# A change to a kernel

A Trainium2 kernel in Tile. Each change is traced through the code before it is run; then its result is given, and at the end why.

## The inputs

From the reference program:

~~~python
kernel_name = 'mk_prb_d2_jaxref_r4_485b62'
~~~

The reference program's inputs, by name, type and shape:

~~~text
L0_attn_hidden_states: float32 [4, 512, 512]
L0_attn_Wq: float32 [512, 2048]
L0_attn_bq: float32 [2048]
L0_attn_Wcmp: float32 [512, 1]
L0_attn_bcmp: float32 [1]
L0_attn_Wk: float32 [512, 128]
L0_attn_bk: float32 [128]
L0_attn_Wv: float32 [512, 128]
L0_attn_bv: float32 [128]
L0_attn_Wlk: float32 [512, 2048]
L0_attn_blk: float32 [2048]
L0_attn_Wlv: float32 [512, 2048]
L0_attn_blv: float32 [2048]
L0_attn_qn_w: float32 [128]
L0_attn_kn_w: float32 [128]
L0_attn_Wo: float32 [2048, 512]
L0_attn_bo: float32 [512]
L0_ffn_Wr: float32 [512, 8]
L0_ffn_We: float32 [8, 512, 512]
L0_ffn_be: float32 [8, 512]
L1_attn_wq_w: float32 [512, 512]
L1_attn_wq_b: float32 [512]
L1_attn_wk_w: float32 [512, 512]
L1_attn_wk_b: float32 [512]
L1_attn_wv_w: float32 [512, 512]
L1_attn_wv_b: float32 [512]
L1_attn_wo_w: float32 [512, 512]
L1_attn_wo_b: float32 [512]
L1_ffn_router_w: float32 [512, 8]
L1_ffn_router_b: float32 [8]
L1_ffn_expert_w: float32 [8, 512, 512]
L1_ffn_expert_b: float32 [8, 512]
L1_ffn_proj_w: float32 [512, 512]
L1_ffn_proj_b: float32 [512]
L1_ffn_norm_w: float32 [512]
~~~

## The kernel

This version passes the check below.

~~~python
import math
from contextlib import ExitStack
import numpy as np
import concourse.bass as bass
import concourse.tile as tile
from concourse import mybir
from concourse.bass import ds, ts
from concourse.masks import make_identity
from concourse._compat import with_exitstack
F32 = mybir.dt.float32
AF = mybir.ActivationFunctionType
ALU = mybir.AluOpType
AX = mybir.AxisListType
PSUM = bass.MemoryType.PSUM
P = 128
B, S, HID = 4, 512, 512
T = B * S
NT = T // P
TC = S // P
KC = HID // P
NH, D = 16, 128
RATIO = 4
C = S // RATIO
E = 8
NH1, D1 = 16, 32
HG = 2
NEG = -1e30
SCALE0 = 1.0 / math.sqrt(D)
SCALE1 = 1.0 / math.sqrt(D1)
@with_exitstack
def two_layers(ctx: ExitStack, tc: tile.TileContext, a: dict, out: bass.AP):
    nc = tc.nc
    V, G, A, PE = nc.vector, nc.gpsimd, nc.scalar, nc.tensor
    const = ctx.enter_context(tc.tile_pool(name="const", bufs=1))
    keep = ctx.enter_context(tc.tile_pool(name="keep", bufs=1))
    small = ctx.enter_context(tc.tile_pool(name="small", bufs=3))
    ps = ctx.enter_context(tc.tile_pool(name="ps", bufs=2, space=PSUM))
    layer0 = ctx.enter_context(ExitStack())
    const0 = layer0.enter_context(tc.tile_pool(name="const0", bufs=1))
    def psum(tag, name):
        return ps.tile([P, 512], F32, tag=tag, name=name, bufs={"mm": 2, "sc": 3, "tr": 2, "cx": 1}[tag])
    def load_const(name, shape, src):
        t = const0.tile(shape, F32, tag=name, name=name)
        nc.scalar.dma_start(out=t, in_=src)
        return t
    acc = keep.tile([P, NT, HID], F32, tag="acc", name="acc")
    xnT = keep.tile([P, KC, T], F32, tag="xnT", name="xnT")
    x_v = a["x"].rearrange("(n p) h -> p n h", p=P)
    for n in range(NT):
        nc.sync.dma_start(out=acc[:, n, :], in_=x_v[:, n, :])
    ident = const.tile([P, P], F32, tag="ident", name="ident")
    make_identity(nc, ident)
    nhalf = const.tile([P, 8], F32, tag="nhalf", name="nhalf")
    G.memset(nhalf, -0.5)
    ones_row = const.tile([1, P], F32, tag="ones_row", name="ones_row")
    G.memset(ones_row, 1.0)
    wr = load_const("wr", [P, KC, E], a["Wr"])
    wcmp = load_const("wcmp", [P, KC], a["Wcmp"])
    bcmp = load_const("bcmp", [1, 1], a["bcmp"])
    wk = load_const("wk", [P, KC, D], a["Wk"].rearrange("(k p) d -> p k d", p=P))
    wv = load_const("wv", [P, KC, D], a["Wv"].rearrange("(k p) d -> p k d", p=P))
    bkv = const0.tile([P, 2, D], F32, tag="bkv", name="bkv")
    nc.scalar.dma_start(out=bkv[:, 0, :], in_=a["bk"].partition_broadcast(P))
    nc.scalar.dma_start(out=bkv[:, 1, :], in_=a["bv"].partition_broadcast(P))
    eidx = const.tile([P, E], F32, tag="eidx", name="eidx")
    nc.scalar.dma_start(out=eidx, in_=a["c_eidx"])
    cmask = load_const("cmask", [P, TC, C], a["c_cmask"])
    lmask = load_const("lmask", [P, 2, P], a["c_lmask"])
    cos = load_const("cos", [P, TC + 1, D], a["c_cos"])
    sin = load_const("sin", [P, TC + 1, D // 2], a["c_sin"])
    nw = const0.tile([P, 2, D], F32, tag="nw", name="nw")
    nc.scalar.dma_start(out=nw[:, 0, :], in_=a["qn_w"].partition_broadcast(P))
    nc.scalar.dma_start(out=nw[:, 1, :], in_=a["kn_w"].partition_broadcast(P))
    beo = const0.tile([E + 1, HID], F32, tag="beo", name="beo")
    nc.scalar.dma_start(out=beo[0:E, :], in_=a["be"])
    nc.scalar.dma_start(out=beo[E : E + 1, :], in_=a["bo"].unsqueeze(0))
    t1 = const0.tile([P, TC + 1, 2, D], F32, tag="t1", name="t1")
    t2 = const0.tile([P, TC + 1, 2, D // 2], F32, tag="t2", name="t2")
    for w in range(2):
        G.tensor_tensor(
            t1[:, :, w, :], cos, nw[:, w, :].unsqueeze(1).to_broadcast([P, TC + 1, D]), ALU.mult
        )
        for half, other in ((0, 1), (1, 0)):
            G.tensor_tensor(
                t2[:, :, w, ts(half, 32)],
                sin[:, :, ts(half, 32)],
                nw[:, w, ts(other, 32)].unsqueeze(1).to_broadcast([P, TC + 1, 32]),
                ALU.mult,
            )
    def rsqrt(out_, in_, mul, add, n):
        G.tensor_scalar(out_, in_, mul, add, ALU.mult, ALU.add)
        G.tensor_tensor(out_, out_, nhalf[:, 0:n], ALU.pow)
    def layernorm(n, pool, stats):
        st = small.tile([P, 6], F32, tag="st", name=f"st_{n}")
        V.bn_stats(st, acc[:, n, :])
        V.bn_aggr(stats[:, n, :], st)
        rsqrt(stats[:, n, 1:2], stats[:, n, 1:2], 1.0, 1e-5, 1)
        xn = pool.tile([P, HID], F32, tag="xn", name=f"xn_{n}")
        V.tensor_scalar(xn, acc[:, n, :], stats[:, n, 0:1], stats[:, n, 1:2], ALU.subtract, ALU.mult)
        tr = psum("tr", f"trx_{n}")
        for k in range(KC):
            PE.transpose(tr[:, ts(k, P)], xn[:, ts(k, P)], ident)
        A.copy(xnT[:, :, ts(n, P)], tr.rearrange("p (k t) -> p k t", k=KC))
    def route(w_sb, bias, gates, pool, name):
        lp = psum("mm", f"lp_{name}")
        for n in range(NT):
            for k in range(KC):
                PE.matmul(
                    lp[:, ts(n, E)], lhsT=xnT[:, k, ts(n, P)], rhs=w_sb[:, k, :],
                    start=(k == 0), stop=(k == KC - 1),
                )
        lp3 = lp[:, 0 : NT * E].rearrange("p (n e) -> p n e", e=E)
        full = [P, NT, E]
        lg = pool.tile(full, F32, tag="lg", name=f"lg_{name}")
        if bias is None:
            V.tensor_copy(lg, lp3)
        else:
            V.tensor_tensor(lg, lp3, bias.unsqueeze(1).to_broadcast(full), ALU.add)
        m, oh = [], []
        for i in range(2):
            mi = pool.tile([P, NT], F32, tag=f"m{i}", name=f"m{i}_{name}")
            V.tensor_reduce(mi, lg, AX.X, ALU.max)
            key = pool.tile(full, F32, tag="key", name=f"key{i}_{name}")
            V.tensor_tensor(key, lg, mi.unsqueeze(2).to_broadcast(full), ALU.is_equal)
            V.tensor_tensor(key, key, eidx.unsqueeze(1).to_broadcast(full), ALU.mult)
            km = pool.tile([P, NT], F32, tag="km", name=f"km{i}_{name}")
            V.tensor_reduce(km, key, AX.X, ALU.max)
            o = pool.tile(full, F32, tag=f"oh{i}", name=f"oh{i}_{name}")
            V.tensor_tensor(o, key, km.unsqueeze(2).to_broadcast(full), ALU.is_equal)
            if i == 0:
                V.scalar_tensor_tensor(
                    lg.rearrange("p n e -> p (n e)"), o.rearrange("p n e -> p (n e)"), -3e38,
                    lg.rearrange("p n e -> p (n e)"), ALU.mult, ALU.add,
                )
            m.append(mi)
            oh.append(o)
        e2 = pool.tile([P, NT], F32, tag="e2", name=f"e2_{name}")
        V.tensor_tensor(e2, m[1], m[0], ALU.subtract)
        A.activation(e2, e2, AF.Exp)
        g1 = pool.tile([P, NT], F32, tag="g1", name=f"g1_{name}")
        V.tensor_scalar(g1, e2, 1.0, None, ALU.add)
        V.reciprocal(g1, g1)
        V.tensor_tensor(e2, e2, g1, ALU.mult)
        V.tensor_tensor(oh[0], oh[0], g1.unsqueeze(2).to_broadcast(full), ALU.mult)
        V.tensor_tensor(oh[1], oh[1], e2.unsqueeze(2).to_broadcast(full), ALU.mult)
        V.tensor_tensor(gates, oh[0], oh[1], ALU.add)
    stats0 = const0.tile([P, NT, 2], F32, tag="stats", name="stats0")
    ckT = const0.tile([P, B, C], F32, tag="ckT", name="ckT")
    cv = const0.tile([P, B, D], F32, tag="cv", name="cv")
    wpool = layer0.enter_context(tc.tile_pool(name="wattn", bufs=2))
    def load_group(g):
        cols = slice(g * HG * D, (g + 1) * HG * D)
        ws, bs = [], []
        bqk = wpool.tile([P, 2, HG * D], F32, tag="bqk", name=f"bqk_{g}")
        bvg = wpool.tile([P, HG * D], F32, tag="bvg", name=f"bvg_{g}")
        for i, nm in enumerate(("Wq", "Wlk", "Wlv")):
            w = wpool.tile([P, KC, HG * D], F32, tag=nm, name=f"{nm}_{g}")
            nc.sync.dma_start(out=w, in_=a[nm][:, cols].rearrange("(k p) c -> p k c", p=P))
            ws.append(w)
            bsrc = a[("bq", "blk", "blv")[i]][cols].partition_broadcast(P)
            nc.sync.dma_start(out=bqk[:, i, :] if i < 2 else bvg, in_=bsrc)
        wo = wpool.tile([P, HG, HID], F32, tag="Wo", name=f"Wo_{g}")
        nc.sync.dma_start(out=wo, in_=a["Wo"][cols, :].rearrange("(h p) c -> p h c", p=P))
        return ws, bqk, bvg, wo
    groups = {0: load_group(0)}
    def rope(qb, tt1, tt2, n, inner, pool, name):
        sq = pool.tile([P, n, D], F32, tag="sq", name=f"sq_{name}")
        A.activation(sq, qb, AF.Square)
        ss = small.tile([P, n], F32, tag="ss", name=f"ss_{name}")
        V.tensor_reduce(ss, sq, AX.X, ALU.add)
        rsqrt(ss, ss, 1.0 / D, 1e-6, n)
        r1 = pool.tile([P, n, D], F32, tag="r1", name=f"r1_{name}")
        r2 = pool.tile([P, n, D // 2], F32, tag="r2", name=f"r2_{name}")
        G.tensor_tensor(inner(r1), inner(qb), tt1, ALU.mult)
        V.tensor_tensor(inner(r2[:, :, 0:32]), inner(qb[:, :, 32:64]), tt2[0], ALU.mult)
        V.tensor_tensor(inner(r2[:, :, 32:64]), inner(qb[:, :, 0:32]), tt2[1], ALU.mult)
        V.tensor_tensor(r1[:, :, 0:64], r1[:, :, 0:64], r2, ALU.add)
        G.tensor_tensor(r1, r1, ss.unsqueeze(2).to_broadcast([P, n, D]), ALU.mult)
        return r1
    def compress(b, pool):
        wps = psum("sc", f"wps_{b}")
        for k in range(KC):
            PE.matmul(wps[0:1, :], lhsT=wcmp[:, k : k + 1], rhs=xnT[:, k, ts(b, S)],
                      start=(k == 0), stop=(k == KC - 1))
        w1 = pool.tile([1, C, RATIO], F32, tag="w1", name=f"w1_{b}")
        V.tensor_scalar(w1, wps[0:1, :].rearrange("p (c r) -> p c r", r=RATIO), bcmp[:, 0:1], None, ALU.add)
        mx = pool.tile([1, C], F32, tag="wmx", name=f"wmx_{b}")
        V.tensor_reduce(mx, w1, AX.X, ALU.max)
        full = [1, C, RATIO]
        V.tensor_tensor(w1, w1, mx.unsqueeze(2).to_broadcast(full), ALU.subtract)
        A.activation(w1, w1, AF.Exp)
        V.tensor_reduce(mx, w1, AX.X, ALU.add)
        V.reciprocal(mx, mx)
        V.tensor_tensor(w1, w1, mx.unsqueeze(2).to_broadcast(full), ALU.mult)
        wB = psum("sc", f"wB_{b}")
        PE.matmul(wB, lhsT=ones_row, rhs=w1.rearrange("p c r -> p (c r)"), start=True, stop=True)
        entT = pool.tile([P, KC, C], F32, tag="entT", name=f"entT_{b}")
        for k in range(KC):
            prod = pool.tile([P, C, RATIO], F32, tag="prod", name=f"prod_{b}_{k}")
            V.tensor_tensor(prod.rearrange("p c r -> p (c r)"), xnT[:, k, ts(b, S)], wB, ALU.mult)
            V.tensor_reduce(entT[:, k, :], prod, AX.X, ALU.add)
        kv = psum("sc", f"kv_{b}")
        for i, w in enumerate((wk, wv)):
            for k in range(KC):
                PE.matmul(kv[:, ts(i, D)], lhsT=entT[:, k, :], rhs=w[:, k, :],
                          start=(k == 0), stop=(k == KC - 1))
        V.tensor_tensor(cv[:, b, :], kv[:, ts(1, D)], bkv[:, 1, :], ALU.add)
        ck = pool.tile([P, 1, D], F32, tag="ck", name=f"ck_{b}")
        V.tensor_tensor(ck[:, 0, :], kv[:, ts(0, D)], bkv[:, 0, :], ALU.add)
        r = rope(ck, t1[:, TC, 1:2, :], (t2[:, TC, 1:2, 0:32], t2[:, TC, 1:2, 32:64]), 1,
                 lambda t: t, pool, f"ck_{b}")
        tr = psum("tr", f"trck_{b}")
        PE.transpose(tr[:, 0:C], r[:, 0, :], ident)
        A.copy(ckT[:, b, :], tr[:, 0:C])
    with tc.tile_pool(name="ffn0", bufs=2) as fp:
        def load_expert(e):
            w = fp.tile([P, KC, HID], F32, tag="we", name=f"we_{e}", bufs=3)
            nc.sync.dma_start(out=w, in_=a["We"][e].rearrange("(k p) f -> p k f", p=P))
            return w
        we = {0: load_expert(0), 1: load_expert(1)}
        for n in range(NT):
            layernorm(n, fp, stats0)
        gates = fp.tile([P, NT, E + 1], F32, tag="gates", name="gates0", bufs=1)
        V.memset(gates[:, :, E : E + 1], 1.0)
        route(wr, None, gates[:, :, 0:E], fp, "r0")
        for n in range(NT):
            gt = psum("sc", f"gt_{n}")
            PE.matmul(gt[0 : E + 1, 0:P], lhsT=gates[:, n, :], rhs=ident, start=True, stop=True)
            gT = fp.tile([E + 1, P], F32, tag="gT", name=f"gT_{n}")
            A.copy(gT, gt[0 : E + 1, 0:P])
            bp = psum("mm", f"bp_{n}")
            PE.matmul(bp, lhsT=gT, rhs=beo, start=True, stop=True)
            V.tensor_tensor(acc[:, n, :], acc[:, n, :], bp, ALU.add)
        for e in range(E):
            if e + 2 < E:
                we[e + 2] = load_expert(e + 2)
            w = we.pop(e)
            for n in range(NT):
                hp = psum("mm" if n % 2 else "sc", f"hp_{e}_{n}")
                for k in range(KC):
                    PE.matmul(hp, lhsT=xnT[:, k, ts(n, P)], rhs=w[:, k, :],
                              start=(k == 0), stop=(k == KC - 1))
                V.scalar_tensor_tensor(acc[:, n, :], hp, gates[:, n, e : e + 1], acc[:, n, :],
                                       ALU.mult, ALU.add)
            if e < B:
                compress(e, fp)
    with tc.tile_pool(name="qkv", bufs=2) as qp, tc.tile_pool(name="att0", bufs=2) as wk0:
        def project(g, b):
            (w_q, w_k, w_v), bqk, bvg, _ = groups[g]
            qkT = qp.tile([P, 2 * HG, S], F32, tag="qkT", name=f"qkT_{g}_{b}")
            lv = qp.tile([P, TC, HG * D], F32, tag="lv", name=f"lv_{g}_{b}")
            todo = []
            def piece(t):
                nm = f"{g}_{b}_{t}"
                cols = ds(b * S + t * P, P)
                pq = psum("mm", f"pq_{nm}")
                for i, w in enumerate((w_q, w_k)):
                    for k in range(KC):
                        PE.matmul(pq[:, ts(i, HG * D)], lhsT=xnT[:, k, cols], rhs=w[:, k, :],
                                  start=(k == 0), stop=(k == KC - 1))
                qb = wk0.tile([P, 2 * HG, D], F32, tag="qb", name=f"qb_{nm}")
                V.tensor_tensor(qb.rearrange("p h d -> p (h d)"), pq,
                                bqk.rearrange("p w c -> p (w c)"), ALU.add)
                pv = psum("mm", f"pv_{nm}")
                for k in range(KC):
                    PE.matmul(pv[:, 0 : HG * D], lhsT=xnT[:, k, cols], rhs=w_v[:, k, :],
                              start=(k == 0), stop=(k == KC - 1))
                V.tensor_tensor(lv[:, t, :], pv[:, 0 : HG * D], bvg, ALU.add)
                r = rope(
                    qb, t1[:, t].unsqueeze(2).to_broadcast([P, 2, HG, D]),
                    [t2[:, t, :, ts(i, 32)].unsqueeze(2).to_broadcast([P, 2, HG, 32]) for i in range(2)],
                    2 * HG, lambda x: x.rearrange("p (w h) d -> p w h d", w=2), wk0, nm,
                )
                def back():
                    tr = psum("tr", f"trq_{nm}")
                    for h in range(2 * HG):
                        PE.transpose(tr[:, ts(h, P)], r[:, h, :], ident)
                    A.copy(qkT[:, :, ts(t, P)], tr.rearrange("p (h t) -> p h t", h=2 * HG))
                return back
            return qkT, lv, piece
        def scores(g, b, h, qkT):
            nm = f"{g}_{b}_{h}"
            sp = psum("sc", f"sp_{nm}")
            for t in range(TC):
                PE.matmul(sp[:, ts(t, C)], lhsT=qkT[:, h, ts(t, P)], rhs=ckT[:, b, :],
                          start=True, stop=True)
            s = wk0.tile([P, TC, C], F32, tag="s", name=f"s_{nm}")
            V.tensor_tensor(s, sp.rearrange("p (t c) -> p t c", c=C), cmask, ALU.add)
            lps = [psum("sc", f"lp{i}_{nm}") for i in range(2)]
            for t in range(TC):
                lo = P if t == 0 else 0
                first = max(t - 1, 0)
                PE.matmul(lps[t // 2][:, ds((t % 2) * 256 + lo, 256 - lo)], lhsT=qkT[:, h, ts(t, P)],
                          rhs=qkT[:, HG + h, first * P : (t + 1) * P], start=True, stop=True)
            lm = small.tile([P, 2, TC], F32, tag="lm", name=f"lm_{nm}")
            l = wk0.tile([P, TC, 2 * P], F32, tag="l", name=f"l_{nm}")
            for t in range(TC):
                lo = P if t == 0 else 0
                V.tensor_tensor_reduce(
                    l[:, t, lo:], lps[t // 2][:, ds((t % 2) * 256 + lo, 256 - lo)],
                    lmask.rearrange("p w j -> p (w j)")[:, lo:], 1.0, -3e38, ALU.add, ALU.max,
                    lm[:, 1, t : t + 1],
                )
            top = small.tile([P, TC, 8], F32, tag="top", name=f"top_{nm}")
            rep = wk0.tile([P, TC, C], F32, tag="rep", name=f"rep_{nm}")
            for t in range(TC):
                V.max(top[:, t, :], s[:, t, :])
                V.match_replace(rep[:, t, :], top[:, t, :], s[:, t, :], NEG)
            V.tensor_copy(lm[:, 0, :], top[:, :, 0])
            V.tensor_scalar(lm, lm, -SCALE0, 1e20, ALU.mult, ALU.min)
            V.tensor_tensor(rep, s, rep, ALU.not_equal)
            sums = small.tile([P, 2, TC], F32, tag="sums", name=f"sums_{nm}")
            for t in range(TC):
                A.activation(s[:, t, :], s[:, t, :], AF.Exp, bias=lm[:, 0, t : t + 1], scale=SCALE0)
            for t in range(TC):
                lo = P if t == 0 else 0
                A.activation(l[:, t, lo:], l[:, t, lo:], AF.Exp, bias=lm[:, 1, t : t + 1],
                             scale=SCALE0, accum_out=sums[:, 1, t : t + 1])
            G.tensor_tensor(s, s, rep, ALU.mult)
            V.tensor_reduce(sums[:, 0, :], s, AX.X, ALU.add)
            V.tensor_scalar(sums, sums, 1e-9, None, ALU.max)
            V.reciprocal(sums, sums)
            V.tensor_scalar(sums, sums, 0.5, None, ALU.mult)
            G.tensor_tensor(s, s, sums[:, 0, :].unsqueeze(2).to_broadcast([P, TC, C]), ALU.mult)
            for t in range(TC):
                lo = P if t == 0 else 0
                V.tensor_scalar(l[:, t, lo:], l[:, t, lo:], sums[:, 1, t : t + 1], None, ALU.mult)
            return s, l
        def turn(g, b, h, s, l):
            nm = f"{g}_{b}_{h}"
            tr = psum("tr", f"trs_{nm}")
            for t in range(TC):
                PE.transpose(tr[:, ts(t, P)], s[:, t, :], ident)
            sT = wk0.tile([P, S], F32, tag="sT", name=f"sT_{nm}")
            A.copy(sT, tr)
            lT = wk0.tile([P, TC, 2 * P], F32, tag="lT", name=f"lT_{nm}")
            for half in range(2):
                tr = psum("tr", f"trl{half}_{nm}")
                n = 512 if half == 0 else 384
                for t in (2 * half, 2 * half + 1):
                    at = (t % 2) * 256
                    PE.transpose(tr[:, ds(at, P)], l[:, t, P:], ident)
                    if t + 1 < TC:
                        PE.transpose(tr[:, ds(at + P, P)], l[:, t + 1, 0:P], ident)
                dst = lT.rearrange("p t q -> p (t q)")[:, ds(half * 512, n)]
                (A.copy if half else V.tensor_copy)(dst, tr[:, 0:n])
            return sT, lT
        def context(g, b, h, sT, lT, lv, cT):
            cx = psum("cx", f"cx_{g}_{b}_{h}")
            PE.matmul(cx, lhsT=cv[:, b, :], rhs=sT, start=True, stop=False)
            for t in range(TC):
                n = 256 if t + 1 < TC else 128
                PE.matmul(cx[:, ds(t * P, n)], lhsT=lv[:, t, ts(h, D)], rhs=lT[:, t, 0:n],
                          start=False, stop=(t == TC - 1))
            A.copy(cT[:, h, :], cx)
        def output(g, b, cT):
            wo = groups[g][3]
            for t in range(TC):
                op = psum("mm", f"op_{g}_{b}_{t}")
                for h in range(HG):
                    PE.matmul(op, lhsT=cT[:, h, ts(t, P)], rhs=wo[:, h, :],
                              start=(h == 0), stop=(h == HG - 1))
                n = b * TC + t
                V.tensor_tensor(acc[:, n, :], acc[:, n, :], op, ALU.add)
        steps = [(g, b) for g in range(NH // HG) for b in range(B)]
        qkT, lv, piece = project(*steps[0])
        for t in range(TC):
            piece(t)()
        for i, (g, b) in enumerate(steps):
            if b == 0 and g + 1 < NH // HG:
                groups[g + 1] = load_group(g + 1)
            nxt = project(*steps[i + 1]) if i + 1 < len(steps) else None
            cT = qp.tile([P, HG, S], F32, tag="cT", name=f"cT_{g}_{b}")
            w0 = scores(g, b, 0, qkT)
            backs = [nxt[2](0)] if nxt else []
            w1_ = scores(g, b, 1, qkT)
            if nxt:
                backs.append(nxt[2](1))
            t0 = turn(g, b, 0, *w0)
            for f in backs:
                f()
            backs = [nxt[2](2)] if nxt else []
            context(g, b, 0, *t0, lv, cT)
            t1_ = turn(g, b, 1, *w1_)
            if nxt:
                backs.append(nxt[2](3))
            context(g, b, 1, *t1_, lv, cT)
            for f in backs:
                f()
            output(g, b, cT)
            if nxt:
                qkT, lv, piece = nxt
    layer0.close()
    w1p = ctx.enter_context(tc.tile_pool(name="w1", bufs=1))
    rw = w1p.tile([P, KC, E], F32, tag="rw", name="rw")
    nc.scalar.dma_start(out=rw, in_=a["rw"])
    rb = w1p.tile([P, E], F32, tag="rb", name="rb")
    nc.scalar.dma_start(out=rb, in_=a["rb"].partition_broadcast(P))
    eb = w1p.tile([P, E, KC], F32, tag="eb", name="eb")
    nc.scalar.dma_start(out=eb, in_=a["eb"])
    rows = {}
    for nm in ("pb", "nw1", "wo_b", "wv_b"):
        rows[nm] = w1p.tile([P, HID], F32, tag=nm, name=nm)
        nc.scalar.dma_start(out=rows[nm], in_=a[nm].partition_broadcast(P))
    qkb = w1p.tile([P, 2, KC], F32, tag="qkb", name="qkb")
    nc.scalar.dma_start(out=qkb, in_=a["qkb"])
    stats1 = w1p.tile([P, NT, 2], F32, tag="stats1", name="stats1")
    wa = {}
    with tc.tile_pool(name="ffn1", bufs=2) as fp:
        def load_expert1(e):
            w = fp.tile([P, KC, HID], F32, tag="ew", name=f"ew_{e}")
            nc.sync.dma_start(out=w, in_=a["ew"][e].rearrange("(k p) f -> p k f", p=P))
            return w
        ew = {0: load_expert1(0)}
        for n in range(NT):
            layernorm(n, fp, stats1)
        gates = fp.tile([P, NT, E], F32, tag="gates1", name="gates1", bufs=1)
        route(rw, rb, gates, fp, "r1")
        comb = fp.tile([P, KC, T], F32, tag="comb", name="comb", bufs=1)
        for e in range(E):
            if e + 1 < E:
                ew[e + 1] = load_expert1(e + 1)
            if e == 1:
                pw = fp.tile([P, KC, HID], F32, tag="pw", name="pw", bufs=1)
                nc.sync.dma_start(out=pw, in_=a["pw"].rearrange("(k p) f -> p k f", p=P))
            if e == 2:
                for nm in ("wqT", "wkT", "wvT", "woT"):
                    wa[nm] = w1p.tile([P, KC, HID], F32, tag=nm, name=nm)
                    nc.sync.dma_start(out=wa[nm], in_=a[nm].rearrange("(k p) f -> p k f", p=P))
            w = ew.pop(e)
            for b in range(B):
                gp = psum("sc", f"gp_{e}_{b}")
                for t in range(TC):
                    n = b * TC + t
                    PE.matmul(gp[:, ts(t, P)], lhsT=gates[:, n, e : e + 1].to_broadcast([P, P]),
                              rhs=ident, start=True, stop=True)
                gB = fp.tile([P, S], F32, tag="gB", name=f"gB_{e}_{b}")
                A.copy(gB, gp)
                for f in range(KC):
                    hp = psum("mm" if f % 2 else "sc", f"h1_{e}_{b}_{f}")
                    for k in range(KC):
                        PE.matmul(hp, lhsT=w[:, k, ts(f, P)], rhs=xnT[:, k, ts(b, S)],
                                  start=(k == 0), stop=(k == KC - 1))
                    sl = fp.tile([P, S], F32, tag="sl", name=f"sl_{e}_{b}_{f}", bufs=3)
                    A.activation(sl, hp, AF.Silu, bias=eb[:, e, f : f + 1])
                    dst = comb[:, f, ts(b, S)]
                    if e == 0:
                        V.tensor_tensor(dst, sl, gB, ALU.mult)
                    else:
                        V.tensor_tensor(sl, sl, gB, ALU.mult)
                        G.tensor_tensor(dst, dst, sl, ALU.add)
        for n in range(NT):
            y = fp.tile([P, HID], F32, tag="y", name=f"y_{n}")
            V.tensor_scalar(y, acc[:, n, :], stats1[:, n, 0:1], stats1[:, n, 1:2], ALU.subtract, ALU.mult)
            op = psum("mm", f"po_{n}")
            for f in range(KC):
                PE.matmul(op, lhsT=comb[:, f, ts(n, P)], rhs=pw[:, f, :],
                          start=(f == 0), stop=(f == KC - 1))
            G.tensor_tensor(y, y, rows["pb"], ALU.add)
            V.tensor_tensor(y, y, op, ALU.add)
            sq = fp.tile([P, HID], F32, tag="ysq", name=f"ysq_{n}")
            ss = small.tile([P, 1], F32, tag="yss", name=f"yss_{n}")
            A.activation(sq, y, AF.Square, accum_out=ss)
            rsqrt(ss, ss, 1.0 / HID, 1e-6, 1)
            V.scalar_tensor_tensor(y, y, ss[:, 0:1], rows["nw1"], ALU.mult, ALU.mult)
            G.tensor_tensor(y, y, rows["wo_b"], ALU.add)
            V.tensor_tensor(acc[:, n, :], acc[:, n, :], y, ALU.add)
    with tc.tile_pool(name="att1", bufs=2) as ap_:
        out_v = out.rearrange("(n p) h -> n p h", p=P)
        NJ = NH1 * D1 // P
        HJ = P // D1
        def values(b):
            v = ap_.tile([P, TC, HID], F32, tag="v", name=f"v1_{b}")
            for t in range(TC):
                vp = psum("mm", f"vp_{b}_{t}")
                for k in range(KC):
                    PE.matmul(vp, lhsT=xnT[:, k, ds(b * S + t * P, P)], rhs=wa["wvT"][:, k, :],
                              start=(k == 0), stop=(k == KC - 1))
                V.tensor_tensor(v[:, t, :], vp, rows["wv_b"], ALU.add)
            return v
        def queries(b, j):
            qk = ap_.tile([P, 2, S], F32, tag="qk", name=f"qk_{b}_{j}")
            for i, nm in enumerate(("wqT", "wkT")):
                qp_ = psum("mm", f"qp_{b}_{j}_{i}")
                for k in range(KC):
                    PE.matmul(qp_, lhsT=wa[nm][:, k, ts(j, P)], rhs=xnT[:, k, ts(b, S)],
                              start=(k == 0), stop=(k == KC - 1))
                A.activation(qk[:, i, :], qp_, AF.Identity, bias=qkb[:, i, j : j + 1])
            return qk
        def weights(b, j, h, qk):
            nm = f"{b}_{j}_{h}"
            rows_ = ds(h * D1, D1)
            mx = small.tile([P, TC], F32, tag="mx1", name=f"mx1_{nm}")
            sm = small.tile([P, TC], F32, tag="sm1", name=f"sm1_{nm}")
            pr = ap_.tile([P, TC, S], F32, tag="pr", name=f"pr_{nm}")
            for t in range(TC):
                sp = psum("sc", f"s1_{nm}_{t}")
                PE.matmul(sp, lhsT=qk[rows_, 0, ts(t, P)], rhs=qk[rows_, 1, :], start=True, stop=True)
                V.tensor_reduce(mx[:, t : t + 1], sp, AX.X, ALU.max, negate=True)
                V.tensor_scalar(mx[:, t : t + 1], mx[:, t : t + 1], SCALE1, None, ALU.mult)
                A.activation(pr[:, t, :], sp, AF.Exp, bias=mx[:, t : t + 1], scale=SCALE1,
                             accum_out=sm[:, t : t + 1])
            V.reciprocal(sm, sm)
            for t in range(TC):
                V.tensor_scalar(pr[:, t, :], pr[:, t, :], sm[:, t : t + 1], None, ALU.mult)
            return pr
        def attend(b, j, h, pr, v, cx):
            nm = f"{b}_{j}_{h}"
            for kc in range(TC):
                tr = psum("tr", f"trp_{nm}_{kc}")
                for t in range(TC):
                    PE.transpose(tr[:, ts(t, P)], pr[:, t, ts(kc, P)], ident)
                pT = ap_.tile([P, S], F32, tag="pT", name=f"pT_{nm}_{kc}", bufs=4)
                (A.copy if kc % 2 else V.tensor_copy)(pT, tr)
                PE.matmul(cx[ds(h * D1, D1), :], lhsT=v[:, kc, ds(j * P + h * D1, D1)], rhs=pT,
                          start=(kc == 0), stop=(kc == TC - 1))
        units = [(b, j, h) for b in range(B) for j in range(NJ) for h in range(HJ)]
        v, qk, cT, cx, pend = None, None, None, None, None
        def finish(b, j, h, pr, v_):
            nonlocal cT, cx
            if h == 0:
                cx = psum("cx", f"cx1_{b}_{j}")
                if j == 0:
                    cT = ap_.tile([P, NJ, S], F32, tag="cT1", name=f"cT1_{b}")
            attend(b, j, h, pr, v_, cx)
            if h == HJ - 1:
                A.copy(cT[:, j, :], cx)
                if j == NJ - 1:
                    for t in range(TC):
                        n = b * TC + t
                        op = psum("mm", f"o1_{n}")
                        for jj in range(NJ):
                            PE.matmul(op, lhsT=cT[:, jj, ts(t, P)], rhs=wa["woT"][:, jj, :],
                                      start=(jj == 0), stop=(jj == NJ - 1))
                        V.tensor_tensor(acc[:, n, :], acc[:, n, :], op, ALU.add)
                        nc.sync.dma_start(out=out_v[n], in_=acc[:, n, :])
        for b, j, h in units:
            if h == 0:
                if j == 0:
                    v = values(b)
                qk = queries(b, j)
            pr = weights(b, j, h, qk)
            if pend is not None:
                finish(*pend)
            pend = (b, j, h, pr, v)
        finish(*pend)
def _constants():
    half = 32
    f = np.float32
    inv = (f(1.0) / np.power(f(10000.0), np.arange(half, dtype=f) * f(2.0 / 64))).astype(f)
    pos = np.arange(S, dtype=f)
    ang = pos[:, None] * inv[None, :]
    c, s = np.cos(ang).astype(f), np.sin(ang).astype(f)
    cos = np.concatenate([c, c, np.ones((S, D - 64), f)], axis=1)
    sin = np.concatenate([-s, s], axis=1)
    ends = np.arange(1, C + 1) * RATIO - 1
    def lay(t):
        return np.ascontiguousarray(
            np.concatenate([t.reshape(TC, P, -1), t[ends][None]], axis=0).transpose(1, 0, 2)
        )
    i = np.arange(P)
    tok = np.arange(S).reshape(TC, P)
    cmask = np.where(ends[None, None, :] <= tok.T[:, :, None], f(0), f(NEG)).astype(f)
    j = np.arange(2 * P)
    rel = i[:, None] + P - j[None, :]
    lmask = np.where((rel >= 0) & (rel <= P), f(0), f(NEG)).astype(f).reshape(P, 2, P)
    return {
        "c_cos": lay(cos),
        "c_sin": lay(sin),
        "c_cmask": np.ascontiguousarray(cmask),
        "c_lmask": lmask,
        "c_eidx": np.ascontiguousarray(np.broadcast_to(np.arange(E, 0, -1, dtype=f), (P, E))),
    }
def kernel(**inputs):
    import concourse.bacc as _bacc
    from concourse.bass_utils import run_bass_kernel_spmd as _run
    x = {k: np.asarray(v) for k, v in inputs.items()}
    def chunked(w):
        return w.reshape(KC, P, -1).transpose(1, 0, 2)
    arrays = {
        "x": x["L0_attn_hidden_states"].reshape(T, HID),
        "Wq": x["L0_attn_Wq"], "bq": x["L0_attn_bq"],
        "Wcmp": chunked(x["L0_attn_Wcmp"])[:, :, 0], "bcmp": x["L0_attn_bcmp"].reshape(1, 1),
        "Wk": x["L0_attn_Wk"], "bk": x["L0_attn_bk"],
        "Wv": x["L0_attn_Wv"], "bv": x["L0_attn_bv"],
        "Wlk": x["L0_attn_Wlk"], "blk": x["L0_attn_blk"],
        "Wlv": x["L0_attn_Wlv"], "blv": x["L0_attn_blv"],
        "qn_w": x["L0_attn_qn_w"], "kn_w": x["L0_attn_kn_w"],
        "Wo": x["L0_attn_Wo"], "bo": x["L0_attn_bo"],
        "Wr": chunked(x["L0_ffn_Wr"]), "We": x["L0_ffn_We"], "be": x["L0_ffn_be"],
        "wqT": x["L1_attn_wq_w"].T, "wkT": x["L1_attn_wk_w"].T,
        "wvT": x["L1_attn_wv_w"].T, "woT": x["L1_attn_wo_w"].T,
        "qkb": np.stack([chunked(x["L1_attn_wq_b"])[:, :, 0], chunked(x["L1_attn_wk_b"])[:, :, 0]], axis=1),
        "wv_b": x["L1_attn_wv_b"], "wo_b": x["L1_attn_wo_b"],
        "rw": chunked(x["L1_ffn_router_w"]), "rb": x["L1_ffn_router_b"],
        "ew": x["L1_ffn_expert_w"],
        "eb": x["L1_ffn_expert_b"].reshape(E, KC, P).transpose(2, 0, 1),
        "pw": x["L1_ffn_proj_w"], "pb": x["L1_ffn_proj_b"], "nw1": x["L1_ffn_norm_w"],
    }
    arrays.update(_constants())
    nc = _bacc.Bacc("TRN2", target_bir_lowering=False, num_devices=1)
    feeds, aps = {}, {}
    for name, v in arrays.items():
        v = np.ascontiguousarray(v)
        feeds[f"in_{name}"] = v
        aps[name] = nc.dram_tensor(f"in_{name}", v.shape, mybir.dt.from_np(v.dtype), kind="ExternalInput").ap()
    out = nc.dram_tensor("out", (T, HID), F32, kind="ExternalOutput").ap()
    with tile.TileContext(nc) as tc:
        two_layers(tc, aps, out)
    r = _run(nc, [feeds], core_ids=[0])
    return r.results[0]["out"].reshape(B, S, HID)
~~~

## The check

Each version is built for the chip and then run in the instruction-level simulator with its race detector on. The run must end, and the outputs must be finite and agree with the reference within bounds. A version can fail by a data race, a semaphore race, a deadlock, NaN or inf, wrong values, a read of memory that it has not written, or a refusal by the build. The simulator fills memory that was never written with NaN and refuses most reads of bytes that still belong to an earlier tile. Tile gives a tile its slot at its first write; tiles of one tag take their slots in the order in which the code first writes them, while other ready work may be reordered; a deadlock over slots is found when the kernel is built.

## Change 1, to the kernel above

~~~diff
--- before.py
+++ after.py
@@ -8,10 +8,12 @@
 from concourse.masks import make_identity
 from concourse._compat import with_exitstack
 F32 = mybir.dt.float32
+I32 = mybir.dt.int32
 AF = mybir.ActivationFunctionType
 ALU = mybir.AluOpType
 AX = mybir.AxisListType
 PSUM = bass.MemoryType.PSUM
+DRAM = bass.MemoryType.DRAM
 P = 128
 B, S, HID = 4, 512, 512
 T = B * S
@@ -22,6 +24,7 @@
 RATIO = 4
 C = S // RATIO
 E = 8
+NS = 2 * T // P + E - 1
 NH1, D1 = 16, 32
 HG = 2
 NEG = -1e30
@@ -71,9 +74,19 @@
     nw = const0.tile([P, 2, D], F32, tag="nw", name="nw")
     nc.scalar.dma_start(out=nw[:, 0, :], in_=a["qn_w"].partition_broadcast(P))
     nc.scalar.dma_start(out=nw[:, 1, :], in_=a["kn_w"].partition_broadcast(P))
-    beo = const0.tile([E + 1, HID], F32, tag="beo", name="beo")
-    nc.scalar.dma_start(out=beo[0:E, :], in_=a["be"])
-    nc.scalar.dma_start(out=beo[E : E + 1, :], in_=a["bo"].unsqueeze(0))
+    bo = const0.tile([P, HID], F32, tag="bo", name="bo")
+    nc.scalar.dma_start(out=bo, in_=a["bo"].partition_broadcast(P))
+    ones_sq = const.tile([P, P], F32, tag="ones_sq", name="ones_sq")
+    G.memset(ones_sq, 1.0)
+    def load_kept(name, shape, src):
+        t = const.tile(shape, F32, tag=name, name=name)
+        nc.scalar.dma_start(out=t, in_=src)
+        return t
+    tri = load_kept("tri", [P, P], a["c_tri"])
+    tri8 = load_kept("tri8", [P, E, E], a["c_tri8"])
+    tile0 = load_kept("tile0", [P, NS], a["c_tile0"])
+    part = load_kept("part", [P, 1], a["c_part"])
+    dram = ctx.enter_context(tc.tile_pool(name="dram", bufs=1, space=DRAM))
     t1 = const0.tile([P, TC + 1, 2, D], F32, tag="t1", name="t1")
     t2 = const0.tile([P, TC + 1, 2, D // 2], F32, tag="t2", name="t2")
     for w in range(2):
@@ -95,13 +108,13 @@
         V.bn_stats(st, acc[:, n, :])
         V.bn_aggr(stats[:, n, :], st)
         rsqrt(stats[:, n, 1:2], stats[:, n, 1:2], 1.0, 1e-5, 1)
-        xn = pool.tile([P, HID], F32, tag="xn", name=f"xn_{n}")
+        xn = pool.tile([P, HID], F32, tag="xn", name=f"xn_{n}", bufs=3)
         V.tensor_scalar(xn, acc[:, n, :], stats[:, n, 0:1], stats[:, n, 1:2], ALU.subtract, ALU.mult)
         tr = psum("tr", f"trx_{n}")
         for k in range(KC):
             PE.transpose(tr[:, ts(k, P)], xn[:, ts(k, P)], ident)
         A.copy(xnT[:, :, ts(n, P)], tr.rearrange("p (k t) -> p k t", k=KC))
-    def route(w_sb, bias, gates, pool, name):
+    def route(w_sb, bias, pool, name):
         lp = psum("mm", f"lp_{name}")
         for n in range(NT):
             for k in range(KC):
@@ -134,16 +147,101 @@
                 )
             m.append(mi)
             oh.append(o)
-        e2 = pool.tile([P, NT], F32, tag="e2", name=f"e2_{name}")
-        V.tensor_tensor(e2, m[1], m[0], ALU.subtract)
-        A.activation(e2, e2, AF.Exp)
-        g1 = pool.tile([P, NT], F32, tag="g1", name=f"g1_{name}")
-        V.tensor_scalar(g1, e2, 1.0, None, ALU.add)
-        V.reciprocal(g1, g1)
-        V.tensor_tensor(e2, e2, g1, ALU.mult)
-        V.tensor_tensor(oh[0], oh[0], g1.unsqueeze(2).to_broadcast(full), ALU.mult)
-        V.tensor_tensor(oh[1], oh[1], e2.unsqueeze(2).to_broadcast(full), ALU.mult)
-        V.tensor_tensor(gates, oh[0], oh[1], ALU.add)
+        gate = pool.tile([P, 2, NT], F32, tag="gate", name=f"gate_{name}", bufs=1)
+        V.tensor_tensor(gate[:, 1, :], m[1], m[0], ALU.subtract)
+        A.activation(gate[:, 1, :], gate[:, 1, :], AF.Exp)
+        V.tensor_scalar(gate[:, 0, :], gate[:, 1, :], 1.0, None, ALU.add)
+        V.reciprocal(gate[:, 0, :], gate[:, 0, :])
+        V.tensor_tensor(gate[:, 1, :], gate[:, 1, :], gate[:, 0, :], ALU.mult)
+        return oh, gate
+    def plan(oh, pool, name):
+        full = [P, NT, E]
+        flat = lambda t: t.rearrange("p n e -> p (n e)")
+        sel = pool.tile(full, F32, tag="sel", name=f"sel_{name}", bufs=1)
+        V.tensor_tensor(sel, oh[0], oh[1], ALU.add)
+        run, s = sel, 1
+        while s < NT:
+            nxt = pool.tile(full, F32, tag="run", name=f"run{s}_{name}")
+            V.tensor_copy(nxt[:, 0:s, :], run[:, 0:s, :])
+            V.tensor_tensor(nxt[:, s:, :], run[:, s:, :], run[:, 0 : NT - s, :], ALU.add)
+            run, s = nxt, 2 * s
+        before = pool.tile(full, F32, tag="before", name=f"before_{name}", bufs=1)
+        V.tensor_tensor(before, run, sel, ALU.subtract)
+        rk = psum("mm", f"rk_{name}")
+        PE.matmul(rk[:, 0 : NT * E], lhsT=tri, rhs=flat(sel), start=True, stop=False)
+        PE.matmul(rk[:, 0 : NT * E], lhsT=ones_sq, rhs=flat(before), start=False, stop=True)
+        PE.matmul(rk[:, ds(NT * E, E)], lhsT=ones_sq, rhs=run[:, NT - 1, :], start=True, stop=True)
+        cnt = pool.tile([P, E], F32, tag="cnt", name=f"cnt_{name}", bufs=1)
+        V.tensor_copy(cnt, rk[:, ds(NT * E, E)])
+        wide = [P, E, NT]
+        big = pool.tile(wide, F32, tag="big", name=f"big_{name}", bufs=1)
+        V.tensor_tensor(big, cnt.unsqueeze(2).to_broadcast(wide),
+                        tile0[:, 0:NT].unsqueeze(1).to_broadcast(wide), ALU.is_gt)
+        nt = pool.tile([P, E], F32, tag="nt", name=f"nt_{name}", bufs=1)
+        V.tensor_reduce(nt, big, AX.X, ALU.add)
+        V.tensor_scalar(nt, nt, float(P), None, ALU.mult)
+        upto = pool.tile([P, E, E], F32, tag="upto", name=f"upto_{name}", bufs=1)
+        V.tensor_tensor(upto, nt.unsqueeze(1).to_broadcast([P, E, E]), tri8, ALU.mult)
+        end = pool.tile([P, E], F32, tag="end", name=f"end_{name}", bufs=1)
+        V.tensor_reduce(end, upto, AX.X, ALU.add)
+        V.tensor_tensor(nt, end, nt, ALU.subtract)
+        pos = pool.tile(full, F32, tag="pos", name=f"pos_{name}", bufs=1)
+        V.tensor_tensor(pos, rk[:, 0 : NT * E].rearrange("p (n e) -> p n e", e=E),
+                        nt.unsqueeze(1).to_broadcast(full), ALU.add)
+        slot = pool.tile([P, 2, NT], I32, tag="slot", name=f"slot_{name}", bufs=1)
+        for k in range(2):
+            own = pool.tile(full, F32, tag="own", name=f"own{k}_{name}")
+            V.tensor_tensor(own, oh[k], pos, ALU.mult)
+            at = pool.tile([P, NT], F32, tag="at", name=f"at{k}_{name}")
+            V.tensor_reduce(at, own, AX.X, ALU.add)
+            V.tensor_copy(slot[:, k, :], at)
+        past = pool.tile([P, NS, E], F32, tag="past", name=f"past_{name}", bufs=1)
+        V.tensor_tensor(past, tile0.unsqueeze(2).to_broadcast([P, NS, E]),
+                        end.unsqueeze(1).to_broadcast([P, NS, E]), ALU.is_ge)
+        te = pool.tile([P, NS], F32, tag="te", name=f"te_{name}", bufs=1)
+        V.tensor_reduce(te, past, AX.X, ALU.add)
+        V.tensor_scalar(te, te, float(E - 1), float(P), ALU.min, ALU.mult)
+        V.tensor_scalar(te, te, part[:, 0:1], None, ALU.add)
+        wrow = pool.tile([P, NS], I32, tag="wrow", name=f"wrow_{name}", bufs=1)
+        V.tensor_copy(wrow, te)
+        return slot, wrow
+    def at_rows(idx):
+        return bass.IndirectOffsetOnAxis(ap=idx, axis=0)
+    def dispatch(stats, slot, pool, name):
+        xs = dram.tile([NS * P, HID], F32, tag=f"xs_{name}", name=f"xs_{name}")
+        for n in range(NT):
+            xn = pool.tile([P, HID], F32, tag="xn", name=f"xd_{name}_{n}", bufs=3)
+            V.tensor_scalar(xn, acc[:, n, :], stats[:, n, 0:1], stats[:, n, 1:2], ALU.subtract, ALU.mult)
+            for k in range(2):
+                G.indirect_dma_start(out=xs, out_offset=at_rows(slot[:, k, n : n + 1]),
+                                     in_=xn, in_offset=None)
+        return xs
+    def expert_tile(i, xs, ys, wrow, w_all, func, pool, name):
+        nm = f"{name}_{i}"
+        w = pool.tile([P, (KC + 1) * HID], F32, tag="we", name=f"we_{nm}")
+        G.indirect_dma_start(out=w, out_offset=None, in_=w_all, in_offset=at_rows(wrow[:, i : i + 1]))
+        xr = pool.tile([P, HID], F32, tag="xr", name=f"xr_{nm}")
+        nc.sync.dma_start(out=xr, in_=xs[ts(i, P), :])
+        tr = psum("tr", f"trm_{nm}")
+        for k in range(KC):
+            PE.transpose(tr[:, ts(k, P)], xr[:, ts(k, P)], ident)
+        xT = pool.tile([P, KC, P], F32, tag="xT", name=f"xT_{nm}")
+        A.copy(xT, tr.rearrange("p (k t) -> p k t", k=KC))
+        hp = psum("sc", f"hp_{nm}")
+        for k in range(KC):
+            PE.matmul(hp, lhsT=xT[:, k, :], rhs=w[:, ts(k, HID)], start=(k == 0), stop=(k == KC - 1))
+        y = pool.tile([P, HID], F32, tag="yr", name=f"yr_{nm}")
+        V.tensor_tensor(y, hp, w[:, ts(KC, HID)], ALU.add)
+        if func is not None:
+            A.activation(y, y, func)
+        nc.sync.dma_start(out=ys[ts(i, P), :], in_=y)
+    def gather(ys, slot, n, pool, name):
+        rs = []
+        for k in range(2):
+            r = pool.tile([P, HID], F32, tag=f"row{k}", name=f"row{k}_{name}_{n}")
+            G.indirect_dma_start(out=r, out_offset=None, in_=ys, in_offset=at_rows(slot[:, k, n : n + 1]))
+            rs.append(r)
+        return rs
     stats0 = const0.tile([P, NT, 2], F32, tag="stats", name="stats0")
     ckT = const0.tile([P, B, C], F32, tag="ckT", name="ckT")
     cv = const0.tile([P, B, D], F32, tag="cv", name="cv")
@@ -213,37 +311,22 @@
         PE.transpose(tr[:, 0:C], r[:, 0, :], ident)
         A.copy(ckT[:, b, :], tr[:, 0:C])
     with tc.tile_pool(name="ffn0", bufs=2) as fp:
-        def load_expert(e):
-            w = fp.tile([P, KC, HID], F32, tag="we", name=f"we_{e}", bufs=3)
-            nc.sync.dma_start(out=w, in_=a["We"][e].rearrange("(k p) f -> p k f", p=P))
-            return w
-        we = {0: load_expert(0), 1: load_expert(1)}
         for n in range(NT):
             layernorm(n, fp, stats0)
-        gates = fp.tile([P, NT, E + 1], F32, tag="gates", name="gates0", bufs=1)
-        V.memset(gates[:, :, E : E + 1], 1.0)
-        route(wr, None, gates[:, :, 0:E], fp, "r0")
+        oh, gate = route(wr, None, fp, "r0")
+        slot, wrow = plan(oh, fp, "p0")
+        xs = dispatch(stats0, slot, fp, "l0")
+        ys = dram.tile([NS * P, HID], F32, tag="ys_l0", name="ys_l0")
         for n in range(NT):
-            gt = psum("sc", f"gt_{n}")
-            PE.matmul(gt[0 : E + 1, 0:P], lhsT=gates[:, n, :], rhs=ident, start=True, stop=True)
-            gT = fp.tile([E + 1, P], F32, tag="gT", name=f"gT_{n}")
-            A.copy(gT, gt[0 : E + 1, 0:P])
-            bp = psum("mm", f"bp_{n}")
-            PE.matmul(bp, lhsT=gT, rhs=beo, start=True, stop=True)
-            V.tensor_tensor(acc[:, n, :], acc[:, n, :], bp, ALU.add)
-        for e in range(E):
-            if e + 2 < E:
-                we[e + 2] = load_expert(e + 2)
-            w = we.pop(e)
-            for n in range(NT):
-                hp = psum("mm" if n % 2 else "sc", f"hp_{e}_{n}")
-                for k in range(KC):
-                    PE.matmul(hp, lhsT=xnT[:, k, ts(n, P)], rhs=w[:, k, :],
-                              start=(k == 0), stop=(k == KC - 1))
-                V.scalar_tensor_tensor(acc[:, n, :], hp, gates[:, n, e : e + 1], acc[:, n, :],
+            G.tensor_tensor(acc[:, n, :], acc[:, n, :], bo, ALU.add)
+        for b in range(B):
+            compress(b, fp)
+        for i in range(NS):
+            expert_tile(i, xs, ys, wrow, a["We"], None, fp, "l0")
+        for n in range(NT):
+            for k, r in enumerate(gather(ys, slot, n, fp, "l0")):
+                V.scalar_tensor_tensor(acc[:, n, :], r, gate[:, k, n : n + 1], acc[:, n, :],
                                        ALU.mult, ALU.add)
-            if e < B:
-                compress(e, fp)
     with tc.tile_pool(name="qkv", bufs=2) as qp, tc.tile_pool(name="att0", bufs=2) as wk0:
         def project(g, b):
             (w_q, w_k, w_v), bqk, bvg, _ = groups[g]
@@ -396,8 +479,6 @@
     nc.scalar.dma_start(out=rw, in_=a["rw"])
     rb = w1p.tile([P, E], F32, tag="rb", name="rb")
     nc.scalar.dma_start(out=rb, in_=a["rb"].partition_broadcast(P))
-    eb = w1p.tile([P, E, KC], F32, tag="eb", name="eb")
-    nc.scalar.dma_start(out=eb, in_=a["eb"])
     rows = {}
     for nm in ("pb", "nw1", "wo_b", "wv_b"):
         rows[nm] = w1p.tile([P, HID], F32, tag=nm, name=nm)
@@ -407,55 +488,34 @@
     stats1 = w1p.tile([P, NT, 2], F32, tag="stats1", name="stats1")
     wa = {}
     with tc.tile_pool(name="ffn1", bufs=2) as fp:
-        def load_expert1(e):
-            w = fp.tile([P, KC, HID], F32, tag="ew", name=f"ew_{e}")
-            nc.sync.dma_start(out=w, in_=a["ew"][e].rearrange("(k p) f -> p k f", p=P))
-            return w
-        ew = {0: load_expert1(0)}
         for n in range(NT):
             layernorm(n, fp, stats1)
-        gates = fp.tile([P, NT, E], F32, tag="gates1", name="gates1", bufs=1)
-        route(rw, rb, gates, fp, "r1")
-        comb = fp.tile([P, KC, T], F32, tag="comb", name="comb", bufs=1)
-        for e in range(E):
-            if e + 1 < E:
-                ew[e + 1] = load_expert1(e + 1)
-            if e == 1:
-                pw = fp.tile([P, KC, HID], F32, tag="pw", name="pw", bufs=1)
-                nc.sync.dma_start(out=pw, in_=a["pw"].rearrange("(k p) f -> p k f", p=P))
-            if e == 2:
+        pw = fp.tile([P, KC, HID], F32, tag="pw", name="pw", bufs=1)
+        nc.sync.dma_start(out=pw, in_=a["pw"].rearrange("(k p) f -> p k f", p=P))
+        oh, gate = route(rw, rb, fp, "r1")
+        slot, wrow = plan(oh, fp, "p1")
+        xs = dispatch(stats1, slot, fp, "l1")
+        ys = dram.tile([NS * P, HID], F32, tag="ys_l1", name="ys_l1")
+        for i in range(NS):
+            if i == NS // 2:
                 for nm in ("wqT", "wkT", "wvT", "woT"):
                     wa[nm] = w1p.tile([P, KC, HID], F32, tag=nm, name=nm)
                     nc.sync.dma_start(out=wa[nm], in_=a[nm].rearrange("(k p) f -> p k f", p=P))
-            w = ew.pop(e)
-            for b in range(B):
-                gp = psum("sc", f"gp_{e}_{b}")
-                for t in range(TC):
-                    n = b * TC + t
-                    PE.matmul(gp[:, ts(t, P)], lhsT=gates[:, n, e : e + 1].to_broadcast([P, P]),
-                              rhs=ident, start=True, stop=True)
-                gB = fp.tile([P, S], F32, tag="gB", name=f"gB_{e}_{b}")
-                A.copy(gB, gp)
-                for f in range(KC):
-                    hp = psum("mm" if f % 2 else "sc", f"h1_{e}_{b}_{f}")
-                    for k in range(KC):
-                        PE.matmul(hp, lhsT=w[:, k, ts(f, P)], rhs=xnT[:, k, ts(b, S)],
-                                  start=(k == 0), stop=(k == KC - 1))
-                    sl = fp.tile([P, S], F32, tag="sl", name=f"sl_{e}_{b}_{f}", bufs=3)
-                    A.activation(sl, hp, AF.Silu, bias=eb[:, e, f : f + 1])
-                    dst = comb[:, f, ts(b, S)]
-                    if e == 0:
-                        V.tensor_tensor(dst, sl, gB, ALU.mult)
-                    else:
-                        V.tensor_tensor(sl, sl, gB, ALU.mult)
-                        G.tensor_tensor(dst, dst, sl, ALU.add)
+            expert_tile(i, xs, ys, wrow, a["ew"], AF.Silu, fp, "l1")
         for n in range(NT):
+            r0, r1 = gather(ys, slot, n, fp, "l1")
+            V.tensor_scalar(r0, r0, gate[:, 0, n : n + 1], None, ALU.mult)
+            V.scalar_tensor_tensor(r0, r1, gate[:, 1, n : n + 1], r0, ALU.mult, ALU.add)
+            tr = psum("tr", f"trc_{n}")
+            for f in range(KC):
+                PE.transpose(tr[:, ts(f, P)], r0[:, ts(f, P)], ident)
+            cT_ = fp.tile([P, KC, P], F32, tag="combT", name=f"combT_{n}")
+            A.copy(cT_, tr.rearrange("p (k t) -> p k t", k=KC))
+            op = psum("mm", f"po_{n}")
+            for f in range(KC):
+                PE.matmul(op, lhsT=cT_[:, f, :], rhs=pw[:, f, :], start=(f == 0), stop=(f == KC - 1))
             y = fp.tile([P, HID], F32, tag="y", name=f"y_{n}")
             V.tensor_scalar(y, acc[:, n, :], stats1[:, n, 0:1], stats1[:, n, 1:2], ALU.subtract, ALU.mult)
-            op = psum("mm", f"po_{n}")
-            for f in range(KC):
-                PE.matmul(op, lhsT=comb[:, f, ts(n, P)], rhs=pw[:, f, :],
-                          start=(f == 0), stop=(f == KC - 1))
             G.tensor_tensor(y, y, rows["pb"], ALU.add)
             V.tensor_tensor(y, y, op, ALU.add)
             sq = fp.tile([P, HID], F32, tag="ysq", name=f"ysq_{n}")
@@ -569,6 +629,10 @@
         "c_sin": lay(sin),
         "c_cmask": np.ascontiguousarray(cmask),
         "c_lmask": lmask,
+        "c_tri": np.triu(np.ones((P, P), f), 1),
+        "c_tri8": np.ascontiguousarray(np.broadcast_to(np.tril(np.ones((E, E), f)), (P, E, E))),
+        "c_tile0": np.ascontiguousarray(np.broadcast_to(np.arange(NS, dtype=f) * P, (P, NS))),
+        "c_part": np.arange(P, dtype=f)[:, None],
         "c_eidx": np.ascontiguousarray(np.broadcast_to(np.arange(E, 0, -1, dtype=f), (P, E))),
     }
 def kernel(**inputs):
@@ -577,6 +641,10 @@
     x = {k: np.asarray(v) for k, v in inputs.items()}
     def chunked(w):
         return w.reshape(KC, P, -1).transpose(1, 0, 2)
+    def by_partition(w, bias):
+        w = w.reshape(E, KC, P, HID).transpose(0, 2, 1, 3).reshape(E, P, KC * HID)
+        bias = np.broadcast_to(bias[:, None, :], (E, P, HID))
+        return np.concatenate([w, bias], axis=2).reshape(E * P, (KC + 1) * HID)
     arrays = {
         "x": x["L0_attn_hidden_states"].reshape(T, HID),
         "Wq": x["L0_attn_Wq"], "bq": x["L0_attn_bq"],
@@ -587,14 +655,13 @@
         "Wlv": x["L0_attn_Wlv"], "blv": x["L0_attn_blv"],
         "qn_w": x["L0_attn_qn_w"], "kn_w": x["L0_attn_kn_w"],
         "Wo": x["L0_attn_Wo"], "bo": x["L0_attn_bo"],
-        "Wr": chunked(x["L0_ffn_Wr"]), "We": x["L0_ffn_We"], "be": x["L0_ffn_be"],
+        "Wr": chunked(x["L0_ffn_Wr"]), "We": by_partition(x["L0_ffn_We"], x["L0_ffn_be"]),
         "wqT": x["L1_attn_wq_w"].T, "wkT": x["L1_attn_wk_w"].T,
         "wvT": x["L1_attn_wv_w"].T, "woT": x["L1_attn_wo_w"].T,
         "qkb": np.stack([chunked(x["L1_attn_wq_b"])[:, :, 0], chunked(x["L1_attn_wk_b"])[:, :, 0]], axis=1),
         "wv_b": x["L1_attn_wv_b"], "wo_b": x["L1_attn_wo_b"],
         "rw": chunked(x["L1_ffn_router_w"]), "rb": x["L1_ffn_router_b"],
-        "ew": x["L1_ffn_expert_w"],
-        "eb": x["L1_ffn_expert_b"].reshape(E, KC, P).transpose(2, 0, 1),
+        "ew": by_partition(x["L1_ffn_expert_w"], x["L1_ffn_expert_b"]),
         "pw": x["L1_ffn_proj_w"], "pb": x["L1_ffn_proj_b"], "nw1": x["L1_ffn_norm_w"],
     }
     arrays.update(_constants())
~~~

### Trace

1. Hunks in order.
- Header: `I32`, `DRAM`, `NS = 2 * T // P + E - 1` = 32 + 7 = 39.
- Constants: `beo` becomes `bo` [128,512]. New in `const`: `ones_sq`, `tri`, `tri8`, `tile0`, `part`. New pool `dram`.
- `layernorm`: `xn` gets 3 slots.
- `route` returns `oh, gate` in place of filling `gates`.
- New `plan`, `dispatch`, `expert_tile`, `gather`; DRAM tiles `xs`, `ys` of [4992,512]; PSUM tags mm, tr, sc.
- Both ffn blocks now run sorted 128-row tiles; `load_expert`, `gT`, `comb`, `gB`, `eb` go.
- Host: `c_tri`, `c_tri8`, `c_tile0`, `c_part`, and `by_partition` weights of [1024,2560].

2. Space. The attention phase was already nearly full, so bytes are needed. `const`: 512+32+512+32 = 1088, plus 512+512+256+160+32 = 1472, gives 2560. `keep` is 65536. `small` is 352*3 = 1056. `const0` is 27200, with `bo` costing the 2048 that `beo` cost. `wattn` is 19456*2 = 38912. Base: 135264. `qkv` adds 32768 and `att0` adds 43008, for 211040. The Trainium skill's SBUF page gives about 208 KiB usable, 212992 bytes. About 1.9 KiB remains.

3. Space in the new ffn0: `we` 20480, `xn` 6144, `xr`+`xT`+`yr` 12288, rows 8192, route tags and `gate` 4608, plan 6272, compress and its rope 16896. The sum is 74880, and with the base 210144. It also fits. The ffn1 block runs after `layer0.close()` has given back 66112 bytes, while `w1` takes about 40 KiB, so it is not tighter.

4. Does `plan` rank correctly? `sel` marks two experts per token. The prefix loop has s = 1, 2, 4, 8 and stops at 16; each `nxt` reads only the preceding `run`, so two slots suffice. `before = run - sel` counts earlier chunks. `lhsT=tri` with `np.triu(..., 1)` has 1 where k < m, so it counts earlier partitions of the chunk. The two matmuls form one closed group over 128 columns. The third, `rk[:, ds(NT * E, E)]` with `start=True`, uses columns 128 to 135 of the same bank; it clears bits, not data, and the first group needs no further accumulation. Ranks survive.

5. Are the tile bounds right? `big` compares a count with 0, 128, ..., 1920, so its sum is ceil(count/128), at most 16. `tri8` lower triangular gives `end[e]` as the inclusive sum times 128, and `end - nt` is the start. The total of ceilings is at most floor((4096 + 8*127)/128) = 39 = NS. Every slot is below 4992, so no scatter index goes out of range, and all 4096 slots are distinct. That matters because the skill's DMA page demands unique indices within one scatter.

6. Weight rows: for tile i, `past` counts ends that do not exceed 128i; `ALU.min` holds it to 7; times 128 plus `part` gives a row in 0..1023. `by_partition` lays row e*128+p out as four K blocks and the bias, matching `w[:, ts(k, HID)]` and `w[:, ts(KC, HID)]`. Indices are int32 by `tensor_copy` from small whole floats. Values agree.

7. Order through DRAM: 32 scatters write `xs` as a whole tile, then `nc.sync.dma_start(out=xr, in_=xs[ts(i, P), :])` reads it on another queue. Queue order would not be enough, but `xs` is a pool tile, whose accesses Tile tracks for semaphores. The same holds for `ys` stores against `gather`. In ffn0 the Pool add of `bo` into `acc` follows dispatch's reads of `acc`, a tracked WAR pair. No unordered pair shows.

8. Slots: can a tag lock up? Each `xn` is read by its transposes or its two scatters and then released. `we`, `xr`, `xT`, `yr` live for one `expert_tile` call. `row0` and `row1` are consumed right after each gather. In `plan`, `own` and `at` die within their trip. In PSUM, `hp` holds one sc slot at a time and `tr` one of two. Apart from `run`, whose two slots suffice, no holder waits for a later tile of its own tag.

9. Operands: GpSimd touches only SBUF and DRAM in the new lines. Each new Vector instruction has at most one PSUM input: `pos` takes `rk`, `y` takes `hp`. A cast f32 to int32 on Vector is plain. Broadcast views are at most three-dimensional. Nothing is refused on these grounds.

10. Who writes each row of `xs` before it is read? The only writer is `G.indirect_dma_start(out=xs, out_offset=at_rows(slot[:, k, n : n + 1]), in_=xn, ...)`: 16 chunks x 2 x 128 = 4096 distinct rows. The reader loops `for i in range(NS)`, i = 0 taking rows 0..127, i = 19 rows 2432..2559, i = 38 rows 4864..4991: all 4992. So 896 rows are read without any writer, whatever the routing. Is there a memset or fill of `xs`? No printed line has one; after `dram.tile(...)` the loop starts with the scatters. If an expert has 500 tokens, its fourth tile has 12 such rows; if only 36 tiles are used, three whole tiles are empty.

11. What do those rows become? The fill is NaN. If the load is not refused, it copies NaN into `xr` partitions. `PE.transpose` contracts over the token partitions against `ident`; its output holds NaN at least in the pad columns, and if evaluated as a product, 0 x NaN spreads into the real tokens of that tile. `A.copy` puts NaN into `xT`, the matmul into `hp`, the bias add into `y`, and the store into `ys`. In pure transpose movement only pad rows are lost, and `gather` takes only assigned slots, so the final output could stay finite. If the load is not refused, the NaN still arises on the way, in layer 0, in Tensor, Scalar and Vector operands.

12. Remaining places: `compress` still reads `xnT` from `layernorm`, unaffected. Layer 1 gathers, weights by `gate`, transposes `r0` and projects with `pw`; its `stats1` and `acc` are still unmodified when `dispatch` reads them. The layer 1 `xs_l1` has the same 896 unwritten rows.

13. Weighing: arithmetic, slots, ordering and space hold. The pad rows of `xs` are unwritten on every schedule and are loaded and computed on. The forecast is a stop on NaN met on the way in the layer 0 expert tiles. It may instead be reported as a read of unwritten memory, the same cause under G. A pass is left only if the DRAM fill or intermediate NaN is not examined and the transpose keeps pad tokens apart.

Verdict before the run: it produces NaN or inf (chance of passing: 13 in 100).

### Result

The version produced NaN or inf.

~~~text
NonfiniteError: xs_l0_520 has 53760 nan elements, 82.03125%
~~~

## Trying a fix

Step 10 found this fault. The message's 53760 NaN elements at 82.03125% imply 65536 elements, the size of one `xs[ts(i, P), :]` load, with 105 of 128 rows unwritten in `xs_l0`. Both layers need defined pad rows, so `dispatch` must fill `xs` before scattering.

~~~diff
--- before.py
+++ after.py
@@ -210,4 +210,8 @@
     def dispatch(stats, slot, pool, name):
         xs = dram.tile([NS * P, HID], F32, tag=f"xs_{name}", name=f"xs_{name}")
+        zero = pool.tile([P, HID], F32, tag="xr", name=f"zero_{name}")
+        V.memset(zero, 0.0)
+        for i in range(NS):
+            nc.sync.dma_start(out=xs[ts(i, P), :], in_=zero)
         for n in range(NT):
             xn = pool.tile([P, HID], F32, tag="xn", name=f"xd_{name}_{n}", bufs=3)
~~~

The 39 stores cover all 4992 rows, and the scatters overwrite 4096 of them. Tile must order these overlapping writes to `xs`. Pad rows become zero, so their outputs are finite and `gather` never selects them. The `xr` tag adds no SBUF bytes, and its first slot is released after the stores. Remaining risks are a missed order between plain stores and indirect scatters, or a later fault in the gathers, layer 1 or space. A pass is more likely. Chance of passing: 84 in 100.

The patched version passed the check.

The pass confirms that `xs` lacked defined pad rows. The patch cures the fault in both layers, since each calls `dispatch`. It stores all 4992 rows where 896 need it, and the overlapping scatters wait for those stores, so that overlap is given up. `ys` needs no fill, as `expert_tile` stores every row. The patched version was not run on a chip.

## Why change 1 failed

Under this check every row that is loaded in the run needs a writer, because the simulator fills memory that was never written with NaN; the code's row count shows that 896 rows have none, whatever the routing. Before the change each expert ran over all tokens from `xnT`, which `layernorm` wrote whole, so no padding existed. Whether old NaN bits on a chip would spread through `PE.transpose(tr[:, ts(k, P)], xr[:, ts(k, P)], ident)` is not settled by the code and was not run.

The trace in hindsight. Step 10 decided it, and its account of a partly filled tile fits the message. Step 11 follows the NaN through the transpose as a conditional; the message names the `xs_l0` buffer itself, so the run likely stopped before that, and the spreading remains unsettled. Step 7 rests on Tile tracking accesses to DRAM tiles; the patched version, which adds fill stores before the scatters, passed with the race detector on. The gap in layer 1 that step 12 names was not reached; the patched version closes it because `dispatch` fills the buffer of each layer.

To carry over. When rows are scattered into fixed-size padded expert tiles, compare the distinct rows written with all rows later loaded, and look for a fill of the remainder in each layer's buffer.
